# Feed-forward phase: last-tile residual and store path, and the spacing of the next tile's transposes

A Trainium2 kernel in raw Bass, reviewed for correctness before it was run.

## The reference

~~~python
import numpy as np
import jax
import jax.numpy as jnp
def _softmax(x, axis=-1):
    return jax.nn.softmax(x, axis=axis)
def _gelu(x):
    return jax.nn.gelu(x, approximate=True)
def _silu(x):
    return jax.nn.silu(x)
def _sigmoid(x):
    return jax.nn.sigmoid(x)
def _layernorm(x, axis=-1, eps=1e-05):
    m = jnp.mean(x, axis=axis, keepdims=True)
    v = jnp.var(x, axis=axis, keepdims=True)
    return (x - m) / jnp.sqrt(v + eps)
def _scatter_add(tgt, idx, src, axis=0):
    return tgt.at[idx].add(src)
def _segment_sum(src, seg, n):
    return jax.ops.segment_sum(src, seg, n)
kernel_name = 'mk_xattn_ffn_d1_seqx_r8_a2aa6d'
def setup_inputs(seed: int=0):
    np.random.seed(seed)
    _w = jnp.asarray
    def _rec_inputs():
        import jax
        import jax.numpy as jnp
        _rk = jax.random.key(seed)
        x = -0.0005207 + 1.001 * jax.random.normal(jax.random.fold_in(_rk, 1), (32, 64, 512), jnp.float32)
        _lenS = 64 - jax.random.randint(jax.random.fold_in(_rk, 7), (32,), 0, max(1, 64 // 4) + 1, jnp.int32)
        _lenS2 = 64 - jax.random.randint(jax.random.fold_in(_rk, 8), (32,), 0, max(1, 64 // 4) + 1, jnp.int32)
        _ctx_4096P = jax.random.normal(jax.random.fold_in(_rk, 11), (32, 16, 512), jnp.float32)
        _ctx_4096c = jax.random.dirichlet(jax.random.fold_in(_rk, 511), 0.3 * jnp.ones((16,), jnp.float32), (32, 64))
        _ctx_4096t = jnp.einsum('bsk,bkd->bsd', _ctx_4096c, _ctx_4096P)
        _ctx_4096t = _ctx_4096t * jax.lax.rsqrt(jnp.mean(jnp.square(_ctx_4096t)) + 1e-12) * 0.953939
        ctx_4096 = -0.00010331 + 0.999899 * (_ctx_4096t + 0.3 * jax.random.normal(jax.random.fold_in(_rk, 611), (32, 64, 512), jnp.float32))
        return (x, ctx_4096)
    x, ctx_4096 = _rec_inputs()
    def _L0_xattn_setup():
        import jax, jax.numpy as jnp
        import numpy as np
        import math
        HIDDEN = 512
        N_HEADS = 32
        HEAD_DIM = 128
        N_KV_HEADS = 4
        N_GROUPS = N_HEADS // N_KV_HEADS
        key = jax.random.key(seed)
        ks = jax.random.split(key, 6)
        B, NL, S = (8, 64, 512)
        latents = jax.random.normal(ks[0], (B, NL, HIDDEN), dtype=jnp.float32)
        context = jax.random.normal(ks[1], (B, S, HIDDEN), dtype=jnp.float32)
        scale = 1.0 / math.sqrt(HIDDEN)
        Wq = jax.random.normal(ks[2], (HIDDEN, N_HEADS * HEAD_DIM), dtype=jnp.float32) * scale
        Wk = jax.random.normal(ks[3], (HIDDEN, N_KV_HEADS * HEAD_DIM), dtype=jnp.float32) * scale
        Wv = jax.random.normal(ks[4], (HIDDEN, N_KV_HEADS * HEAD_DIM), dtype=jnp.float32) * scale
        Wo = jax.random.normal(ks[5], (N_HEADS * HEAD_DIM, HIDDEN), dtype=jnp.float32) * scale
        return {'latents': latents, 'context': context, 'Wq': Wq, 'Wk': Wk, 'Wv': Wv, 'Wo': Wo}
    _L0_xattn_all = _L0_xattn_setup()
    _L0_xattn_in = {k: v for k, v in _L0_xattn_all.items() if k in ('Wq', 'Wk', 'Wv', 'Wo')}
    del _L0_xattn_all
    def _L0_ffn_setup():
        import jax, jax.numpy as jnp
        import numpy as np
        DIM = 512
        INTER = 1792
        SPARSITY = 32
        RANK = 16
        key = jax.random.key(seed)
        ks = jax.random.split(key, 5)
        B, T = (32, 1)
        x = jax.random.normal(ks[0], (B, T, DIM), dtype=jnp.float32)
        c1_w = jax.random.normal(ks[1], (RANK, DIM), dtype=jnp.float32) * (1.0 / np.sqrt(DIM))
        c2_w = jax.random.normal(ks[2], (INTER, RANK), dtype=jnp.float32) * (1.0 / np.sqrt(RANK))
        w1 = jax.random.normal(ks[3], (INTER, DIM), dtype=jnp.float32) * (1.0 / np.sqrt(DIM))
        w2t = jax.random.normal(ks[4], (INTER, DIM), dtype=jnp.float32) * (1.0 / np.sqrt(INTER))
        return {'x': x, 'c1_w': c1_w, 'c2_w': c2_w, 'w1': w1, 'w2t': w2t}
    _L0_ffn_all = _L0_ffn_setup()
    _L0_ffn_in = {k: v for k, v in _L0_ffn_all.items() if k in ('c1_w', 'c2_w', 'w1', 'w2t')}
    del _L0_ffn_all
    return {'x': x, 'ctx_4096': ctx_4096, 'L0_xattn_Wq': _L0_xattn_in['Wq'], 'L0_xattn_Wk': _L0_xattn_in['Wk'], 'L0_xattn_Wv': _L0_xattn_in['Wv'], 'L0_xattn_Wo': _L0_xattn_in['Wo'], 'L0_ffn_c1_w': _L0_ffn_in['c1_w'], 'L0_ffn_c2_w': _L0_ffn_in['c2_w'], 'L0_ffn_w1': _L0_ffn_in['w1'], 'L0_ffn_w2t': _L0_ffn_in['w2t']}
def reference(x, ctx_4096, L0_xattn_Wq, L0_xattn_Wk, L0_xattn_Wv, L0_xattn_Wo, L0_ffn_c1_w, L0_ffn_c2_w, L0_ffn_w1, L0_ffn_w2t):
    import jax
    import jax.numpy as jnp
    def _L0_xattn_ref(latents, context, Wq, Wk, Wv, Wo):
        import jax, jax.numpy as jnp
        import numpy as np
        import math
        HIDDEN = 512
        N_HEADS = 32
        HEAD_DIM = 128
        N_KV_HEADS = 4
        N_GROUPS = N_HEADS // N_KV_HEADS
        b, q_len, _ = latents.shape
        kv_len = q_len + context.shape[1]
        hidden_states = jnp.concatenate([context, latents], axis=1)
        q = (latents @ Wq).reshape(b, q_len, N_KV_HEADS, N_GROUPS, HEAD_DIM)
        k = (hidden_states @ Wk).reshape(b, kv_len, N_KV_HEADS, HEAD_DIM)
        v = (hidden_states @ Wv).reshape(b, kv_len, N_KV_HEADS, HEAD_DIM)
        scale = 1.0 / math.sqrt(HEAD_DIM)
        scores = jnp.einsum('bqhgd,bkhd->bhgqk', q, k) * scale
        attn = jax.nn.softmax(scores.astype(jnp.float32), axis=-1).astype(q.dtype)
        out = jnp.einsum('bhgqk,bkhd->bqhgd', attn, v)
        out = out.reshape(b, q_len, N_HEADS * HEAD_DIM)
        return out @ Wo
    def _L0_ffn_ref(x, c1_w, c2_w, w1, w2t):
        import jax, jax.numpy as jnp
        import numpy as np
        DIM = 512
        INTER = 1792
        SPARSITY = 32
        RANK = 16
        B, T, M = x.shape
        xf = x.reshape(B * T, M)
        inter = xf @ c1_w.T @ c2_w.T
        n_blocks = INTER // SPARSITY
        blk = inter.reshape(B * T, n_blocks, SPARSITY)
        idx = jnp.argmax(blk, axis=-1) + jnp.arange(0, INTER, SPARSITY)
        w1_g = w1[idx]
        w2_g = w2t[idx]
        h = jax.nn.relu(jnp.einsum('bkm,bm->bk', w1_g, xf))
        out = jnp.einsum('bk,bkm->bm', h, w2_g)
        return out.reshape(B, T, M)
    x = x + _L0_xattn_ref(_layernorm(x, axis=-1), ctx_4096, L0_xattn_Wq, L0_xattn_Wk, L0_xattn_Wv, L0_xattn_Wo)
    x = x + _L0_ffn_ref(_layernorm(x, axis=-1), L0_ffn_c1_w, L0_ffn_c2_w, L0_ffn_w1, L0_ffn_w2t)
    return x
_drawn_inputs = setup_inputs
def setup_inputs(seed=0):
    import zlib
    import numpy as np
    out = dict(_drawn_inputs(seed))
    spreads = {}
    factors = {}
    for name, (base, spread) in spreads.items():
        noise = np.random.default_rng([zlib.crc32(name.encode()), seed]).standard_normal(out[name].shape)
        drawn = base * np.exp(spread * noise) if base else spread * noise
        out[name] = jnp.asarray(drawn.astype(out[name].dtype))
    for name, factor in factors.items():
        out[name] = (out[name] * factor).astype(out[name].dtype)
    return out
~~~

## The kernel before

This version passed the check below.

Parts that the change does not touch are left out, as marked.

~~~python
from contextlib import ExitStack
import concourse.bass as bass
from concourse import mybir
F32 = mybir.dt.float32
F32R = mybir.dt.float32r
BF16 = mybir.dt.bfloat16
ALU = mybir.AluOpType
ACT = mybir.ActivationFunctionType
AXIS = mybir.AxisListType
P = 128
B, L, D = 32, 64, 512
HEADS, GROUPS, DH = 32, 4, 128
HG = HEADS // GROUPS
KEYS = 2 * L
KC = D // P
TOKENS = B * L
INTER, SPARSE = 1792, 32
NI = INTER // P
EPS = 1e-5
KT = 4
NKT = B // KT
TB = 8
TT = TB * L
NT = B // TB
TC = TT // P
FN = 448
FQ = INTER // FN
FB = FN // SPARSE
RANK = 16
RANK_STEP = 32
# ... lines 31 to 34 left out
class Names:
    def __init__(self, nc, stack, phase):
        self.nc, self.stack, self.phase = nc, stack, phase
    def sb(self, name, shape, dtype=F32):
        return self.stack.enter_context(self.nc.sbuf_tensor(f"{self.phase}_{name}", shape, dtype))
    def ps(self, name, shape=(P, 512), dtype=F32):
        return self.stack.enter_context(self.nc.psum_tensor(f"{self.phase}_{name}", list(shape), dtype))
    def sem(self, name):
        return self.stack.enter_context(self.nc.semaphore(f"{self.phase}_{name}"))
def three_passes(nc, out, stationary, moving, start, stop):
    (sh, sl), (mh, ml) = stationary, moving
    nc.tensor.matmul(out, sh, mh, start=start, stop=False)
    nc.tensor.matmul(out, sh, ml, start=False, stop=False)
    return nc.tensor.matmul(out, sl, mh, start=False, stop=stop)
def inverse_root(nc, dve, var, std, guess, step, out, done, before):
# ... lines 50 to 54 left out
    dve.wait_ge(done, before + 3)
    nc.vector.scalar_tensor_tensor(out[:], step[:, 1], 1.5, guess[:], ALU.add, ALU.mult).then_inc(done, 1)
    dve.wait_ge(done, before + 4)
def set_identity(nc, pool, ident, ident_set, ident_done):
# ... lines 59 to 62 left out
class Shared:
    RAW = 4
# ... lines 65 to 102 left out
class Front:
    def __init__(self, nc, stack, shared, x1_d):
# ... lines 105 to 128 left out
        self.t_low = n.sem("t_low")
    def load(self, sp, T):
        sp.dma_start(self.x[:], self.x1_d[T]).then_inc(self.loaded, 16)
    def statistics(self, dve, T, c):
        if c == 0:
            dve.wait_ge(self.loaded, 16 * (T + 1))
        self.nc.vector.bn_stats(self.stats[:, c], self.x[:, c]).then_inc(self.stats_done, 1)
    def variance(self, dve, T):
# ... lines 137 to 143 left out
        dve.wait_ge(self.meanvar_done, T + 1)
        nc.vector.tensor_scalar(self.var[:], self.meanvar[:, :, 1], EPS, None, ALU.add).then_inc(self.var_done, 1)
    def root(self, act, T):
        act.wait_ge(self.var_done, T + 1)
# ... lines 148 to 154 left out
    def transpose(self, pe, T, c, banks):
        pe.wait_ge(self.norm_done, TC * (T + 1))
        wait(pe, self.xT_low, KC * T + c - 1)
        for i in range(TC):
            last = self.nc.tensor.transpose(banks[c % 2][:, i * P:(i + 1) * P], self.x[:, i, c * P:(c + 1) * P],
                                            self.shared.ident[:])
        last.then_inc(self.xT_done, 1)
    def high_xT(self, act, T, c, banks):
        act.wait_ge(self.xT_done, KC * T + c + 1)
        self.nc.scalar.activation(self.xT[:, 0, c], banks[c % 2][:], ACT.Copy).then_inc(self.xT_high, 1)
    def low_xT(self, dve, T, c, banks):
        dve.wait_ge(self.xT_high, KC * T + c + 1)
        self.nc.vector.tensor_tensor(self.xT[:, 1, c], banks[c % 2][:], self.xT[:, 0, c],
# ... lines 168 to 190 left out
def project_keys_values(nc, shared, wq_raw, x, ctxT, wq, wk, wv, kT_d, v_d, xnT_d):
    with ExitStack() as stack:
# ... lines 193 to 251 left out
        def _(sp):
            def load(pair, p):
                i = 2 * pair + p
                wait(sp, xn_done, i - 1)
# ... lines 256 to 304 left out
        def _(act):
# ... lines 306 to 314 left out
            def split(pair, p):
                i = 2 * pair + p
                act.wait_ge(xT_done, i + 1)
                for c in range(2):
                    nc.scalar.activation(h[:, p, 0, 2 * c:2 * c + 2, :, L:],
# ... lines 320 to 349 left out
        def _(dve):
            def layer_norm(pair, p):
# ... lines 352 to 362 left out
                dve.wait_ge(meanvar_done, i + 1)
                nc.vector.tensor_scalar(var[:], meanvar[:, :, 1], EPS, None, ALU.add).then_inc(var_done, 1)
                dve.wait_ge(std_done, i + 1)
                inverse_root(nc, dve, var, std, guess, step, rstd, rstd_step, 4 * i)
                wait(dve, xT_done, i)
                for r in range(2):
                    last = nc.vector.tensor_scalar(xn[:, r], x_in[:, p, r], meanvar[:, r, 0:1], rstd[:, r:r + 1],
# ... lines 370 to 399 left out
        def _(pe):
            def transpose(pair, p):
# ... lines 402 to 404 left out
                for c in range(KC):
                    for r in range(2):
                        last = nc.tensor.transpose(xT[c // 2][:, c % 2, r * P:(r + 1) * P],
                                                   xn[:, r, c * P:(c + 1) * P], ident[:])
                last.then_inc(xT_done, 1)
            def body(pair, p):
                i = 2 * pair + p
# ... lines 412 to 435 left out
def attend(nc, shared, wq_raw, front, x, wq, wo, c1, c2, w1, kT_d, v_d, xnT_d, x1_d):
    with ExitStack() as stack:
# ... lines 438 to 440 left out
        HALVES = 2
        ROOT_AT, XT_AT, T_AT = 0, 3, 7
# ... lines 443 to 495 left out
        def alternating(T, g):
            return isinstance(T, int) and T == 0 and g < 2
        def earlier(T, g, steps):
            return (T, g - steps) if g >= steps else (T - 1, g - steps + GROUPS)
        def draining(T, g, j, step):
            return j if isinstance(T, int) and (T, g) == (NT, step) else None
        def next_wo(T, g, j, c):
            first = isinstance(T, int) and (T, g, j) == (0, 1, 7)
            last = isinstance(T, int) and (T, g, j) == (NT, 1, 7)
            if last or not (c or first):
                return None
            number = HG * (GROUPS * T + g - 2) + j + 1
            head_group = (g - 2) % GROUPS if j < 7 else (g - 1) % GROUPS
            return number, head_group, (j + 1) % 8
        block = stack.enter_context(nc.Block())
        @block.sync
        def _(sp):
            def body(T, g, a, b, c):
                u = GROUPS * T + g
                if isinstance(T, int) and (T, g) == (NT, 0):
                    sp.wait_ge(x1_stored, 16)
                    front.load(sp, 0)
                    sp.wait_ge(wq_low, HG * GROUPS * NT)
                    sp.dma_start(wq_raw[:, 0], c1).then_inc(shared.c1_loaded, 16)
                    sp.dma_start(wq_raw[:, 1:], w1[:, :shared.W1_EARLY]).then_inc(shared.w1_loaded, 16)
                    sp.wait_ge(s_done, TB * (GROUPS * NT - 1))
                    sp.dma_start(c2_raw, c2).then_inc(shared.c2_loaded, 16)
                for j in range(HG):
                    slot = HG * u + j
                    first = isinstance(T, int) and T == 0
                    if a and j == 0 and g == 0 and not first:
                        load_xT(T, 0)
                    if a and not (first and slot < RAW):
                        wait(sp, wq_low, slot - RAW + 1)
                        shared.load_wq(sp, wq, wq_raw, HG * g + j)
# ... lines 531 to 559 left out
        def _(pool):
            def body(T, g, a, b, c):
                u = GROUPS * T + g
                for j in range(HG):
                    if a and not (isinstance(T, int) and u == 0 and j < 2):
                        pool.wait_ge(wq_high, HG * u + j + 1)
                        nc.gpsimd.tensor_tensor(wq_s[:, j % 2, 1], wq_raw[:, j % RAW], wq_s[:, j % 2, 0],
# ... lines 567 to 584 left out
        def _(act):
# ... lines 586 to 597 left out
            def high_o(T, g, j, b, c):
                if not (b if j else c):
                    return
                u = GROUPS * T + g
                og, oj = (earlier(T, g, 1)[1], j - 1) if j else (earlier(T, g, 2)[1], HG - 1)
                act.wait_ge(pv_done, HG * (u - 1) + j)
                if oj == 0:
# ... lines 605 to 607 left out
            def body(T, g, a, b, c):
                u = GROUPS * T + g
                steady = a and b and c
                late = a and b and not c
                for j in range(HG):
                    slot = HG * u + j
# ... lines 614 to 616 left out
                    filling = isinstance(T, int) and 0 < slot < 2 * HG
                    if a and not (isinstance(T, int) and slot <= 2 * HG):
                        high_wq(T, g, j)
                    if filling and b:
                        high_wq(0, (g * HG + j + 1) // HG, (j + 1) % HG)
                    if b:
                        act.wait_ge(max_done, batch + 1)
                        wait(act, prob_done, HALVES * batch)
                        for i in range(4):
                            last = nc.scalar.activation(e[:, i], s_ps[:, i], ACT.Exp, bias=negmax[:, i:i + 1],
                                                        accum_out=total[:, i:i + 1])
                            if i % 2:
                                last.then_inc(e_done, 1)
                    if not steady:
                        high_o(T, g, j, b, c)
                    if late and j >= 1:
                        copy_q(T, g, j - 1)
                    if b:
                        act.wait_ge(pT_done, batch + 1)
                        wait(act, pv_done, batch)
                        nc.scalar.activation(probT[:, 0], pT_ps[:], ACT.Copy).then_inc(pT_high, 1)
                    if filling and not b:
                        high_wq(0, (g * HG + j + 1) // HG, (j + 1) % HG)
                    after = next_wo(T, g, j, c)
                    if after:
                        number, _, head = after
                        act.wait_ge(wo_loaded[head % 2], 16 * (number // 2 + 1) if isinstance(number, int)
                                    else 16 * (4 * (u - 2) + (j + 1) // 2 + 1))
                        wait(act, wo_done, number - 1)
                        nc.scalar.activation(wo_s[:, head % 2, 0], wo_raw[:, head % 2], ACT.Copy).then_inc(wo_high, 1)
                    if a and (not late or j == HG - 1):
                        copy_q(T, g, j)
                    if c and g == 2 and j == 1 and not (isinstance(T, int) and T == 0):
                        store_x1(T)
                    last, final = draining(T, g, j, 0), draining(T, g, j, 1)
# ... lines 652 to 658 left out
                    if last == 1 + shared.W1_EARLY:
                        act.wait_ge(shared.c2_loaded, 16)
                        nc.scalar.activation(shared.c2_s, c2_raw, ACT.Copy).then_inc(shared.c2_high, 1)
                    if final == ROOT_AT:
                        front.root(act, 0)
                    if final in range(XT_AT, XT_AT + KC):
                        front.high_xT(act, 0, final - XT_AT, front_banks)
                    if final == T_AT:
                        front.high_t(act, 0, front_banks)
            def store_x1(T):
                act.wait_ge(acc_read, TC * T)
                act.dma_start(x1_d[T - 1], x1[:]).then_inc(x1_stored, 16)
            rounds(act, body)
            store_x1(NT)
        @block.vector
        def _(dve):
# ... lines 675 to 678 left out
            def low_o(T, g, j, b, c):
                if not (b if j else c):
                    return
                og, oj = (earlier(T, g, 1)[1], j - 1) if j else (earlier(T, g, 2)[1], HG - 1)
                dve.wait_ge(o_high, HG * (GROUPS * T + g - 1) + j)
                part = o[:, og % 2, :, :, oj * L:(oj + 1) * L]
                nc.vector.tensor_tensor(part[:, 1], o_ps[:].rearrange("p (h t) -> p h t", h=HG), part[:, 0],
                                        ALU.subtract).then_inc(o_low, 1)
            def body(T, g, a, b, c):
                u = GROUPS * T + g
                steady = a and b and c
                for j in range(HG):
# ... lines 691 to 695 left out
                    if b:
                        wait(dve, pT_done, batch)
                        for half in range(HALVES):
# ... lines 699 to 703 left out
                            nc.vector.tensor_tensor(prob[:, rows], e[:, rows],
                                                    inverse[:, rows].unsqueeze(2).to_broadcast([P, 2, KEYS]),
                                                    ALU.mult).then_inc(prob_done, 1)
                    if not steady:
                        low_o(T, g, j, b, c)
                        if b and j < HG - 1:
# ... lines 710 to 714 left out
                    if last == HG - 1:
                        dve.wait_ge(shared.c2_high, 1)
                        nc.vector.tensor_tensor(shared.c2_s[P // 2:P], c2_raw[P // 2:P], shared.c2_s[P // 2:P],
                                                ALU.subtract).then_inc(shared.c2_low, 1)
                    if final == ROOT_AT:
                        for chunk in range(TC):
                            front.statistics(dve, 0, chunk)
                        front.variance(dve, 0)
                        front.invert(dve, 0)
                        for chunk in range(TC):
                            front.apply(dve, 0, chunk)
                    if final in range(XT_AT, XT_AT + KC):
                        front.low_xT(dve, 0, final - XT_AT, front_banks)
                    if final == T_AT:
                        front.low_t(dve, 0, front_banks)
                if c and g == 1 and not (isinstance(T, int) and T == 0):
                    dve.wait_ge(x_loaded, 16 * T)
                    dve.wait_ge(wo_done, HG * (u - 1))
                    for i in range(TC):
                        nc.vector.tensor_tensor(x1[:, i], x1[:, i], acc[i][:], ALU.add).then_inc(acc_read, 1)
            rounds(dve, body)
        @block.tensor
        def _(pe):
# ... lines 738 to 754 left out
            def times_v(bT, bg, j):
# ... lines 756 to 759 left out
                wait(pe, o_low, batch)
                three_passes(nc, o_ps[:], [v[:, bg % 2, s, j] for s in range(2)],
                             [probT[:, s] for s in range(2)], True, True).then_inc(pv_done, 1)
            def project_q(T, g, j, chunks):
                u = GROUPS * T + g
                slot = HG * u + j
                if chunks[0] == 0:
                    pe.wait_ge(wq_low, slot + 1)
                    wait(pe, q_copied, slot - 1 if alternating(T, g) else slot)
                    if j == 0 and g % 2 == 0:
                        pe.wait_ge(xT_loaded[g // 2], 32 * (T + 1))
                for i in chunks:
                    last = three_passes(nc, q_bank(T, g, j)[:], [wq_s[:, j % 2, s, i] for s in range(2)],
                                        [xT[g // 2][:, s, i] for s in range(2)], i == 0, i == KC - 1)
                if chunks[-1] == KC - 1:
                    last.then_inc(q_done, 1)
            def project_out(T, g, cg, j, chunks):
# ... lines 777 to 779 left out
                if j == 0 and cg == 0 and chunks[0] == 0:
                    wait(pe, acc_read, TC * (T if g >= 2 else T - 1))
                for i in chunks:
                    if j == 0 and i == 0:
                        pe.wait_ge(o_low, HG * (u - 1) - 1)
                    if j == 0 and i == TC - 1:
                        pe.wait_ge(o_low, HG * (u - 1))
                    last = three_passes(nc, acc[i][:], [o[:, cg % 2, s, j, i * P:(i + 1) * P] for s in range(2)],
                                        [wo_s[:, j % 2, s] for s in range(2)],
                                        cg == 0 and j == 0, cg == GROUPS - 1 and j == HG - 1)
                if chunks[-1] == TC - 1:
                    last.then_inc(wo_done, 1)
            def body(T, g, a, b, c):
# ... lines 793 to 796 left out
                SPLIT = 2
                for j in range(HG):
                    batch = HG * (u - 1) + j
                    final = draining(T, g, j, 1)
                    if final in range(XT_AT, XT_AT + KC):
                        front.transpose(pe, 0, final - XT_AT, front_banks)
                    if final == T_AT:
                        pe.wait_ge(shared.c1_low, 1)
                        front.project_t(pe, 0, front_banks)
                    if not (a and b and c):
                        if b and j == 0:
                            scores(bT, bg, 0)
# ... lines 809 to 827 left out
def feed_forward(nc, shared, front, x1_d, w1, w2, out):
    with ExitStack() as stack:
# ... lines 830 to 842 left out
        hidden = n.sb("hidden", [P, NI, TT])
        used_s = n.sb("used_s", [P, 2, 2, TT], F32R)
        w1_raw = hidden
        acc = [n.ps(f"acc{c}") for c in range(TC)]
        h_ps = [n.ps(f"h{i}") for i in range(2)]
        m_ps = [n.ps(f"m{i}") for i in range(2)]
        cT_ps = m_ps[0][:].bitcast(BF16)[:, 0:TT]
        ident_bf_done = n.sem("ident_bf_done")
        leader_step = n.sem("leader_step")
        leader_done = n.sem("leader_done")
        w1_high, w1_low = shared.w1_high, shared.w1_low
        w2_high = n.sem("w2_high")
        w2_low = n.sem("w2_low")
        score_done = n.sem("score_done")
        top_done = n.sem("top_done")
        chosen_done = n.sem("chosen_done")
        h_done = n.sem("h_done")
        relu_done = n.sem("relu_done")
        cT_done = n.sem("cT_done")
        cT_copied = n.sem("cT_copied")
        mask_done = n.sem("mask_done")
        used_done = n.sem("used_done")
        used_high = n.sem("used_high")
        used_low = n.sem("used_low")
        out_done = n.sem("out_done")
        y_done = n.sem("y_done")
        w2_loaded = [n.sem(f"w2_loaded{i}") for i in range(2)]
        x_res_loaded = [n.sem(f"x_res_loaded{i}") for i in range(2)]
        y_stored = [n.sem(f"y_stored{i}") for i in range(2)]
        W1_LOADS = [3, 4, 5, 7, 10, NI]
        w1_loaded = [n.sem(f"w1_loaded{i}") for i in range(len(W1_LOADS) - 1)]
        EARLY, ROOT_AT, XT_AT, T_AT = 10, 4, 7, 10
        AHEAD = EARLY_W1
        BEHIND = 6
        X1_AT = 8
        def w1_parts(i, c):
            chunk = shared.w1_s[:, i] if i < EARLY_W1 else w1_later[:, i - EARLY_W1]
            return [chunk[:, s, c] for s in range(2)]
        def w1_load(i):
            return max(m for m in range(len(W1_LOADS) - 1) if W1_LOADS[m] <= i)
        def tiles(engine, body):
            body(0, True, False)
            with engine.Fori(1, NT - 1) as T:
                body(T, False, False)
            body(NT - 1, False, True)
        block = stack.enter_context(nc.Block())
        @block.sync
        def _(sp):
            def next_tile(T):
                sp.wait_ge(front.xT_done, KC * (T + 1))
                front.load(sp, T + 1)
            for m in range(len(W1_LOADS) - 1):
                at = slice(W1_LOADS[m], W1_LOADS[m + 1])
                sp.dma_start(w1_raw[:, at].rearrange("p i n -> p (i n)"),
                             w1[:, at].rearrange("p i c n -> p (i c n)")).then_inc(w1_loaded[m], 16)
            for i in range(NI):
                if i == 2:
                    next_tile(0)
                if i == X1_AT:
                    sp.wait_ge(shared.x1_stored, 16 * NT)
                wait(sp, w2_low, i - 1)
                sp.dma_start(raw[:, i % 2], w2[i * P:(i + 1) * P]).then_inc(w2_loaded[i % 2], 16)
            sp.wait_ge(w2_low, NI)
            def residual(T, c):
                if c < 2:
                    wait(sp, y_stored[c], 32 * T)
                else:
                    sp.wait_ge(y_stored[c % 2], 32 * T + 16)
                sp.dma_start(x_res[:, c % 2], x1_d[T, :, c]).then_inc(x_res_loaded[c % 2], 16)
            def store(T, c):
                sp.wait_ge(y_done, TC * T + c + 1)
                sp.dma_start(out[T, :, c], x_res[:, c % 2]).then_inc(y_stored[c % 2], 16)
            def body(T, first, last):
                if not first and not last:
                    next_tile(T)
                residual(T, 0)
                residual(T, 1)
                for c in range(TC):
                    store(T, c)
                    if c < 2:
                        residual(T, c + 2)
            tiles(sp, body)
            for i in range(2):
                sp.wait_ge(y_stored[i], 32 * NT)
        @block.gpsimd
        def _(pool):
            nc.gpsimd.memset(leader_f[:], -1.0).then_inc(leader_step, 1)
            pool.wait_ge(leader_step, 1)
            nc.gpsimd.affine_select(out=leader_f[:], in_=leader_f[:], compare_op=ALU.is_gt, fill=0.0, base=0,
                                    pattern=[[1, P]], channel_multiplier=-1).then_inc(leader_step, 1)
            pool.wait_ge(leader_step, 2)
            nc.gpsimd.affine_select(out=leader_f[:].rearrange("p (b s) -> p b s", s=SPARSE),
                                    in_=leader_f[:].rearrange("p (b s) -> p b s", s=SPARSE),
                                    compare_op=ALU.is_ge, fill=0.0, base=0,
                                    pattern=[[-SPARSE, P // SPARSE], [0, SPARSE]],
                                    channel_multiplier=1).then_inc(leader_step, 1)
            pool.wait_ge(leader_step, 3)
            nc.gpsimd.affine_select(out=leader_f[:], in_=leader_f[:], compare_op=ALU.not_equal, fill=1.0, base=0,
                                    pattern=[[-1, P]], channel_multiplier=1).then_inc(leader_step, 1)
            def low_w1(i):
                pool.wait_ge(w1_high, i + 1)
                nc.gpsimd.tensor_tensor(w1_later[:, i - EARLY_W1, 1], w1_raw[:, i].rearrange("p (c n) -> p c n", c=KC),
                                        w1_later[:, i - EARLY_W1, 0], ALU.subtract).then_inc(w1_low, 1)
            def low_w2(i):
                pool.wait_ge(w2_high, i + 1)
                nc.gpsimd.tensor_tensor(w2_s[:, i, 1], raw[:, i % 2], w2_s[:, i, 0], ALU.subtract).then_inc(w2_low, 1)
            for i in range(NI):
                if i + AHEAD < NI:
                    low_w1(i + AHEAD)
                if i >= BEHIND:
                    low_w2(i - BEHIND)
# ... lines 954 to 956 left out
        def _(act):
# ... lines 958 to 969 left out
            def high_used(T, i):
                number = NI * T + i
                act.wait_ge(used_done, number + 1)
                wait(act, out_done, number - 1)
                nc.scalar.activation(used_s[:, i % 2, 0], hidden[:, i], ACT.Copy).then_inc(used_high, 1)
            def body(T, first, last):
                for i in range(NI):
                    number = NI * T + i
                    if first:
                        if i + AHEAD < NI:
                            high_w1(i + AHEAD)
                        if i >= BEHIND:
                            high_w2(i - BEHIND)
                    act.wait_ge(h_done, number + 1)
                    wait(act, used_low, number - NI + 1)
                    nc.scalar.activation(hidden[:, i], h_ps[i % 2][:], ACT.Relu).then_inc(relu_done, 1)
                    if i == EARLY:
                        copy_chosenT(T, 0)
                    if i == EARLY + 1:
                        copy_chosenT(T, 1)
                        high_used(T, 0)
                    if i == EARLY + 2:
                        high_used(T, 1)
                for i in range(NI):
                    if i + 2 < NI:
                        copy_chosenT(T, i + 2)
                        high_used(T, i + 2)
                    if first and i < BEHIND:
                        high_w2(NI - BEHIND + i)
                    if last:
                        continue
                    if i == ROOT_AT:
                        front.root(act, T + 1)
                    if i in (XT_AT, XT_AT + 1):
                        for c in range(2 * (i - XT_AT), 2 * (i - XT_AT + 1)):
                            front.high_xT(act, T + 1, c, h_ps)
                    if i == T_AT:
                        act.wait_ge(score_done, TC * FQ * (T + 1))
                        front.high_t(act, T + 1, h_ps)
            tiles(act, body)
        @block.vector
        def _(dve):
            def choose(T, m):
                c, f = m // FQ, m % FQ
                number = TC * FQ * T + m
                scores = m_ps[m % 2][:, 0:FN].rearrange("p (b s) -> p b s", s=SPARSE)
                dve.wait_ge(score_done, number + 1)
                nc.vector.tensor_reduce(top[:, m % 2], scores, AXIS.X, ALU.max).then_inc(top_done, 1)
                dve.wait_ge(top_done, number + 1)
                if m == 0:
                    wait(dve, cT_done, NI * T)
                nc.vector.tensor_tensor(chosen[:, c, f * FN:(f + 1) * FN].rearrange("p (b s) -> p b s", s=SPARSE), scores,
                                        top[:, m % 2].unsqueeze(2).to_broadcast([P, FB, SPARSE]),
                                        ALU.is_equal).then_inc(chosen_done, 1)
            def use(T, i):
                number = NI * T + i
                dve.wait_ge(relu_done, NI * T + max(i, EARLY + i + 1 if i < 2 else NI))
                dve.wait_ge(mask_done, number + 1)
                nc.vector.scalar_tensor_tensor(hidden[:, i], m_ps[1][:], 0.0, hidden[:, i], ALU.max,
                                               ALU.mult).then_inc(used_done, 1)
                dve.wait_ge(used_high, number + 1)
                nc.vector.tensor_tensor(used_s[:, i % 2, 1], hidden[:, i], used_s[:, i % 2, 0],
                                        ALU.subtract).then_inc(used_low, 1)
            def add_x(T, chunks):
                for c in chunks:
                    dve.wait_ge(x_res_loaded[c % 2], 32 * T + 16 * (c // 2 + 1))
                    nc.vector.tensor_tensor(x_res[:, c % 2], x_res[:, c % 2], acc[c][:], ALU.add).then_inc(y_done, 1)
            def body(T, first, last):
                for i in range(NI):
                    if i < TC * FQ // 2:
                        choose(T, 2 * i)
                        choose(T, 2 * i + 1)
                    if i == TC * FQ // 2 and not first:
                        add_x(T - 1, (2, 3))
                    if i in (EARLY + 1, EARLY + 2):
                        use(T, i - EARLY - 1)
                for i in range(NI):
                    if i + 2 < NI:
                        use(T, i + 2)
                    if last:
                        continue
                    if i < TC:
                        front.statistics(dve, T + 1, i)
                    if i == ROOT_AT - 1:
                        front.variance(dve, T + 1)
                    if i == ROOT_AT + 1:
                        front.invert(dve, T + 1)
                    if i in (ROOT_AT + 1, ROOT_AT + 2):
                        for c in range(2 * (i - ROOT_AT - 1), 2 * (i - ROOT_AT)):
                            front.apply(dve, T + 1, c)
                    if i in (XT_AT, XT_AT + 1):
                        for c in range(2 * (i - XT_AT), 2 * (i - XT_AT + 1)):
                            front.low_xT(dve, T + 1, c, h_ps)
                    if i == T_AT:
                        front.low_t(dve, T + 1, h_ps)
                dve.wait_ge(out_done, NI * (T + 1))
                add_x(T, (0, 1))
                if last:
                    add_x(T, (2, 3))
            nc.vector.tensor_copy(ident_bf[:], ident[:]).then_inc(ident_bf_done, 1)
            dve.wait_ge(leader_step, 4)
            nc.vector.tensor_copy(leader[:], leader_f[:]).then_inc(leader_done, 1)
            tiles(dve, body)
        @block.tensor
        def _(pe):
            def score(T, m):
                c, f = m // FQ, m % FQ
                number = TC * FQ * T + m
                wait(pe, chosen_done, number - 1)
                nc.tensor.matmul(m_ps[m % 2][:, 0:FN], t_s[:, c * P:(c + 1) * P], c2_s[:, f * FN:(f + 1) * FN],
                                 start=True, stop=True).then_inc(score_done, 1)
            def transpose_chosen(T, i):
                number = NI * T + i
                wait(pe, cT_copied, number)
                for c in range(TC):
                    last = nc.tensor.transpose(cT_ps[:, c * P:(c + 1) * P], chosen[:, c, i * P:(i + 1) * P], ident_bf[:])
                last.then_inc(cT_done, 1)
            def mask(T, i):
                number = NI * T + i
                pe.wait_ge(cT_copied, number + 1)
                wait(pe, used_done, number)
                nc.tensor.matmul(m_ps[1][:], leader[:], chosenT[:], start=True, stop=True).then_inc(mask_done, 1)
            def down(T, i, first):
                number = NI * T + i
                pe.wait_ge(used_low, number + 1)
                if first:
                    pe.wait_ge(w2_low, i + 1)
                if i == 0:
                    wait(pe, y_done, TC * T)
                for c in range(TC):
                    last = three_passes(nc, acc[c][:], [used_s[:, i % 2, s, c * P:(c + 1) * P] for s in range(2)],
                                        [w2_s[:, i, s] for s in range(2)], i == 0, i == NI - 1)
                last.then_inc(out_done, 1)
            def body(T, first, last):
                pe.wait_ge(front.t_low, 2 * (T + 1))
                wait(pe, used_done, NI * T)
                for i in range(NI):
                    number = NI * T + i
                    if first:
                        pe.wait_ge(w1_low, i + 1)
                    wait(pe, relu_done, number - 1)
                    for half in range(2):
                        if i < TC * FQ // 2:
                            score(T, 2 * i + half)
                        for c in range(KC // 2 * half, KC // 2 * (half + 1)):
                            last_mm = three_passes(nc, h_ps[i % 2][:], w1_parts(i, c),
                                                   [xT[:, s, c] for s in range(2)], c == 0, c == KC - 1)
                    last_mm.then_inc(h_done, 1)
                    if i == EARLY:
                        pe.wait_ge(chosen_done, TC * FQ * (T + 1))
                        if first:
                            pe.wait_ge(ident_bf_done, 1)
                        transpose_chosen(T, 0)
                    if i == EARLY + 1:
                        if first:
                            pe.wait_ge(leader_done, 1)
                        mask(T, 0)
                        transpose_chosen(T, 1)
                    if i == EARLY + 2:
                        mask(T, 1)
                for i in range(NI):
                    if i + 2 < NI:
                        transpose_chosen(T, i + 2)
                    down(T, i, first)
                    if not last:
                        if i in (XT_AT, XT_AT + 1):
                            for c in range(2 * (i - XT_AT), 2 * (i - XT_AT + 1)):
                                front.transpose(pe, T + 1, c, h_ps)
                        if i == T_AT:
                            front.project_t(pe, T + 1, h_ps)
                    if i + 2 < NI:
                        mask(T, i + 2)
            tiles(pe, body)
def build(nc, x, ctxT, wq, wk, wv, wo, c1, c2, w1, w2, out):
    kT_d = nc.dram_tensor("kT_d", [GROUPS, P, NKT, KT * KEYS], F32, kind="Internal").ap()
    v_d = nc.dram_tensor("v_d", [GROUPS, 2, P, NKT, KT, DH], F32, kind="Internal").ap()
    xnT_d = nc.dram_tensor("xnT_d", [2, NT, P, KC, 2, KT, L], F32, kind="Internal").ap()
    x1_d = nc.dram_tensor("x1_d", [NT, P, TC, D], F32, kind="Internal").ap()
    with ExitStack() as stack:
        shared = Shared(nc, stack)
        front = Front(nc, stack, shared, x1_d)
        with nc.sbuf_tensor("wq_raw", [P, shared.RAW, KC, DH], F32) as wq_raw:
            project_keys_values(nc, shared, wq_raw, x, ctxT, wq, wk, wv, kT_d, v_d, xnT_d)
            attend(nc, shared, wq_raw, front, x, wq, wo, c1, c2, w1, kT_d, v_d, xnT_d, x1_d)
        feed_forward(nc, shared, front, x1_d, w1, w2, out)
def kernel(x, ctx_4096, L0_xattn_Wq, L0_xattn_Wk, L0_xattn_Wv, L0_xattn_Wo,
           L0_ffn_c1_w, L0_ffn_c2_w, L0_ffn_w1, L0_ffn_w2t):
    import numpy as np
    import concourse.bacc as bacc
    from concourse.bass_utils import run_bass_kernel_spmd
    x, ctx, wq, wk, wv, wo, c1, c2, w1, w2 = (np.asarray(a) for a in (
        x, ctx_4096, L0_xattn_Wq, L0_xattn_Wk, L0_xattn_Wv, L0_xattn_Wo,
        L0_ffn_c1_w, L0_ffn_c2_w, L0_ffn_w1, L0_ffn_w2t))
    c1_at = np.zeros((P, KC, P), c1.dtype)
    c2_at = np.zeros((P, INTER), c2.dtype)
# ... lines 1165 to 1179 left out
    aps = [nc.dram_tensor(name, list(a.shape), mybir.dt.from_np(a.dtype), kind="ExternalInput").ap()
           for name, a in arrays.items()]
    out = nc.dram_tensor("out", [TOKENS, D], F32, kind="ExternalOutput").ap()
    build(nc, *aps, out.rearrange("(t c p) d -> t p c d", c=TC, p=P))
    result = run_bass_kernel_spmd(nc, [arrays], core_ids=[0]).results[0]["out"]
    return result.reshape(B, L, D)
~~~

## The change

The change shortens the tail of the feed-forward phase. For the last token tile, the whole residual is loaded early into the now idle `front.x`. The four accumulators are then added and stored one by one as each bank's final matmul completes, signalled by a new `acc_done` and drained through `y_last_stored`. It also spreads the next tile's four transposes over four down-projection steps, one per step, and moves the rank projection to step 12, so PE, ACT and DVE wait less on each other.

~~~diff
--- before.py
+++ after.py
@@ -867,12 +867,14 @@
         out_done = n.sem("out_done")
         y_done = n.sem("y_done")
         w2_loaded = [n.sem(f"w2_loaded{i}") for i in range(2)]
         x_res_loaded = [n.sem(f"x_res_loaded{i}") for i in range(2)]
+        acc_done = n.sem("acc_done")
+        y_last_stored = n.sem("y_last_stored")
         y_stored = [n.sem(f"y_stored{i}") for i in range(2)]
         W1_LOADS = [3, 4, 5, 7, 10, NI]
         w1_loaded = [n.sem(f"w1_loaded{i}") for i in range(len(W1_LOADS) - 1)]
-        EARLY, ROOT_AT, XT_AT, T_AT = 10, 4, 7, 10
+        EARLY, ROOT_AT, XT_AT, T_AT = 10, 4, 7, 12
         AHEAD = EARLY_W1
         BEHIND = 6
         X1_AT = 8
         def w1_parts(i, c):
@@ -912,9 +914,16 @@
             def store(T, c):
                 sp.wait_ge(y_done, TC * T + c + 1)
                 sp.dma_start(out[T, :, c], x_res[:, c % 2]).then_inc(y_stored[c % 2], 16)
             def body(T, first, last):
-                if not first and not last:
+                if last:
+                    sp.wait_ge(front.xT_done, KC * NT)
+                    front.load(sp, T)
+                    for c in range(TC):
+                        sp.wait_ge(y_done, TC * T + c + 1)
+                        sp.dma_start(out[T, :, c], front.x[:, c]).then_inc(y_last_stored, 16)
+                    return
+                if not first:
                     next_tile(T)
                 residual(T, 0)
                 residual(T, 1)
                 for c in range(TC):
@@ -922,9 +931,10 @@
                     if c < 2:
                         residual(T, c + 2)
             tiles(sp, body)
             for i in range(2):
-                sp.wait_ge(y_stored[i], 32 * NT)
+                sp.wait_ge(y_stored[i], 32 * (NT - 1))
+            sp.wait_ge(y_last_stored, 16 * TC)
         @block.gpsimd
         def _(pool):
             nc.gpsimd.memset(leader_f[:], -1.0).then_inc(leader_step, 1)
             pool.wait_ge(leader_step, 1)
@@ -999,11 +1009,10 @@
                     if last:
                         continue
                     if i == ROOT_AT:
                         front.root(act, T + 1)
-                    if i in (XT_AT, XT_AT + 1):
-                        for c in range(2 * (i - XT_AT), 2 * (i - XT_AT + 1)):
-                            front.high_xT(act, T + 1, c, h_ps)
+                    if i in range(XT_AT, XT_AT + KC):
+                        front.high_xT(act, T + 1, i - XT_AT, h_ps)
                     if i == T_AT:
                         act.wait_ge(score_done, TC * FQ * (T + 1))
                         front.high_t(act, T + 1, h_ps)
             tiles(act, body)
@@ -1056,17 +1065,20 @@
                         front.invert(dve, T + 1)
                     if i in (ROOT_AT + 1, ROOT_AT + 2):
                         for c in range(2 * (i - ROOT_AT - 1), 2 * (i - ROOT_AT)):
                             front.apply(dve, T + 1, c)
-                    if i in (XT_AT, XT_AT + 1):
-                        for c in range(2 * (i - XT_AT), 2 * (i - XT_AT + 1)):
-                            front.low_xT(dve, T + 1, c, h_ps)
+                    if i in range(XT_AT, XT_AT + KC):
+                        front.low_xT(dve, T + 1, i - XT_AT, h_ps)
                     if i == T_AT:
                         front.low_t(dve, T + 1, h_ps)
-                dve.wait_ge(out_done, NI * (T + 1))
-                add_x(T, (0, 1))
                 if last:
-                    add_x(T, (2, 3))
+                    dve.wait_ge(front.loaded, 16 * (NT + 1))
+                    for c in range(TC):
+                        dve.wait_ge(acc_done, c + 1)
+                        nc.vector.tensor_tensor(front.x[:, c], front.x[:, c], acc[c][:], ALU.add).then_inc(y_done, 1)
+                else:
+                    dve.wait_ge(out_done, NI * (T + 1))
+                    add_x(T, (0, 1))
             nc.vector.tensor_copy(ident_bf[:], ident[:]).then_inc(ident_bf_done, 1)
             dve.wait_ge(leader_step, 4)
             nc.vector.tensor_copy(leader[:], leader_f[:]).then_inc(leader_done, 1)
             tiles(dve, body)
@@ -1088,19 +1100,22 @@
                 number = NI * T + i
                 pe.wait_ge(cT_copied, number + 1)
                 wait(pe, used_done, number)
                 nc.tensor.matmul(m_ps[1][:], leader[:], chosenT[:], start=True, stop=True).then_inc(mask_done, 1)
-            def down(T, i, first):
+            def down(T, i, first, last):
                 number = NI * T + i
                 pe.wait_ge(used_low, number + 1)
                 if first:
                     pe.wait_ge(w2_low, i + 1)
                 if i == 0:
                     wait(pe, y_done, TC * T)
                 for c in range(TC):
-                    last = three_passes(nc, acc[c][:], [used_s[:, i % 2, s, c * P:(c + 1) * P] for s in range(2)],
+                    last_mm = three_passes(nc, acc[c][:], [used_s[:, i % 2, s, c * P:(c + 1) * P] for s in range(2)],
                                         [w2_s[:, i, s] for s in range(2)], i == 0, i == NI - 1)
-                last.then_inc(out_done, 1)
+                    if last and i == NI - 1:
+                        last_mm.then_inc(acc_done, 1)
+                if not (last and i == NI - 1):
+                    last_mm.then_inc(out_done, 1)
             def body(T, first, last):
                 pe.wait_ge(front.t_low, 2 * (T + 1))
                 wait(pe, used_done, NI * T)
                 for i in range(NI):
@@ -1129,13 +1144,12 @@
                         mask(T, 1)
                 for i in range(NI):
                     if i + 2 < NI:
                         transpose_chosen(T, i + 2)
-                    down(T, i, first)
+                    down(T, i, first, last)
                     if not last:
-                        if i in (XT_AT, XT_AT + 1):
-                            for c in range(2 * (i - XT_AT), 2 * (i - XT_AT + 1)):
-                                front.transpose(pe, T + 1, c, h_ps)
+                        if i in range(XT_AT, XT_AT + KC):
+                            front.transpose(pe, T + 1, i - XT_AT, h_ps)
                         if i == T_AT:
                             front.project_t(pe, T + 1, h_ps)
                     if i + 2 < NI:
                         mask(T, i + 2)
~~~

## The check

The check is the build for the chip, then a run in the instruction-level simulator with its race detector on. The run must end, and the outputs must be finite and agree with the reference within bounds. The ways it can end:

A. it passes
B. a data race: two accesses to the same memory (SBUF, PSUM or DRAM) that nothing orders, a PSUM bank conflict among them
C. a semaphore race: a wait that different increments can meet, or an increment or clear that is not ordered with a wait and can change what the wait sees
D. deadlock or hang: instructions wait on each other for ever, whether the build finds the cycle, the simulator stops, or the run times out
E. NaN or inf turns up in an output or on the way
F. wrong values: finite, but they differ from the reference by more than the check allows
G. a read of memory that was never written or still holds another tile's data, or an access out of bounds
H. the build refuses the kernel: no space, an operand or instruction that the hardware rules do not allow, or a check of the builder such as low-precision accumulation
I. the chip stops the program with an error

## The review, before the run

The constants are NT=4, TC=4, KC=4 and NI=14. `tiles` runs T=0, a loop over T=1 and 2, then T=3 as last.

**Reuse of `front.x` (highest risk).** Tile 3's rows are loaded by `next_tile(2)`, used by DVE statistics and `apply`, and read by PE transposes during T=2. The new load sits behind `sp.wait_ge(front.xT_done, KC * NT)`, which is 16. `xT_done` rises four per tile for tiles 0 to 3, so 16 means the last transpose has read the buffer. Those transposes waited on `norm_done`, so the DVE work on the buffer is ordered as well. This is the chain `next_tile` already relied on. `x1_d` was complete at `sp.wait_ge(shared.x1_stored, 16 * NT)`.

**`front.loaded`.** Loads of tiles 0, 1, 2 and 3 plus the extra one make five, or 80. DVE waits for `16 * (NT + 1)` = 80. The fifth load is issued only after the statistics wait for 64 has passed, so two loads never share the count in flight.

**`acc_done` and PSUM.** On T=3, i=13 each `acc[c]` group ends with one increment, and DVE waits for `c + 1`. PE matmuls complete in order, so the count identifies the accumulator. Each `acc` is a [128, 512] fp32 tensor, exactly one bank. DVE therefore reads bank c while PE writes a different one. No PE write to `acc` follows.

**`out_done`.** It now totals 55 instead of 56. The remaining waits are ACT's `number - 1`, at most 54, and DVE's `NI * (T + 1)` for T up to 2, at most 42. DVE no longer waits for 56. Renaming the local to `last_mm` keeps the new `last` parameter from being overwritten.

**`y_done` and stores.** At T=3, i=8 DVE runs `add_x(2, (2, 3))`, reaching 12. The last four adds give 13 to 16, and SP waits for `TC * T + c + 1`, the same numbers. PE's `wait(pe, y_done, TC * T)` is still met at 12. `y_stored[i]` receives two stores for each of three tiles, 96 = `32 * (NT - 1)`. `y_last_stored` receives 4 × 16 and is read only at its full total.

**SP order.** SP reaches the extra load after `store(2, 3)`, which needs `y_done` 12. DVE produces that in T=3's first loop, before it waits for 80, so there is no cycle.

**Spread transposes (least trust).** Chunk c now runs at i = 7+c on all three engines.
- PE transpose c needs `xT_low` of chunk c−2. DVE finishes chunk 0 at i=7 and PE needs it at i=9; chunk 1 is finished at i=8 and needed at i=10.
- At i=7 DVE first runs `use(T, 9)`, which needs `mask(T, 9)`. PE issues that at i=7 after transpose 0, whose own wait is already met.
- ACT runs `copy_chosenT(9)`, `high_used(9)`, then `high_xT(0)`, matching DVE's order.
- `norm_done` is complete after DVE's i=6, before i=7.

No cycle appears. The `h_ps` banks are free by then, because `down(T, 7)` waits for `used_low`, whose producer waited for every relu of the tile.

**T_AT = 12.** `project_t` follows all four chunks; DVE lows chunk 3 at i=10. This resembles the attend phase, where the projection step also follows the last transpose step. The next tile's first matmul into `h_ps` is held by `pe.wait_ge(front.t_low, 2 * (T + 1))`. ACT still waits for all scores before it overwrites `t_s`. The bodies of `project_t`, `high_t` and `low_t` are not shown, but their calling order is unchanged.

**Shapes, dtype, capacity, numerics.** `front.x` is [P, TC, D], like `x1_d[T]`. It is loaded by a non-casting SP DMA from fp32, so storing it to fp32 `out` is legal. The add has one SBUF and one PSUM input, as before. No SBUF or PSUM is added, only two semaphores. The sum is the same arithmetic.

Chances: A 92%, B 2%, C 1%, D 2%, E 0.5%, F 1%, G 0.5%, H 1%, I 0%.

Forecast: A.

## The result

The version passed the check.

## Which parts matter

Each of these was run through the same check:

- the change without its part at lines 874 to 916 (from `EARLY, ROOT_AT, XT_AT, T_AT = 10, 4, 7, 10`) of the kernel before: deadlocked ("DeadlockException: Deadlock detected! / simulate(): machine quiescent with 34 timeline(s) still parked — deadlock: /   core 0 I-10544: parked on DeviceAcquire { device: Engine { engine: PE, component: WAIT_STAGE }, role: OTHER, parts: DeviceParts { mask: 65535, mode: 0 } }")
- the change without its part at lines 926 to 926 (from `sp.wait_ge(y_stored[i], 32 * NT)`) of the kernel before: deadlocked ("DeadlockException: Deadlock detected! / simulate(): machine quiescent with 5 timeline(s) still parked — deadlock: /   core 0 I-11760: parked on SemWait { wait: SyncWait { sync_type: semaphore, id: 97, ant_name: Some("barrier_Pool_Activation_PE_DVE_SP_release"), wait_mode: sem_ge_imm, wait_value: Some(1), wait_reg: None }, receive_overhead_ns: 4 }")
- the change without its part at lines 1003 to 1068 (from `if i in (XT_AT, XT_AT + 1):`) of the kernel before: deadlocked ("DeadlockException: Deadlock detected! / simulate(): machine quiescent with 7 timeline(s) still parked — deadlock: /   core 0 I-10510: parked on SemWait { wait: SyncWait { sync_type: semaphore, id: 198, ant_name: Some("ff_cT_copied"), wait_mode: sem_ge_imm, wait_value: Some(12), wait_reg: None }, receive_overhead_ns: 12 }")

## Why

**Same step on three engines.** PE, ACT and DVE each walk the second `for i in range(NI)` loop in program order. Chunk c of the next tile now belongs to i = 7+c on all three: `front.transpose(pe, T + 1, i - XT_AT, h_ps)`, `front.high_xT(act, T + 1, i - XT_AT, h_ps)` and the matching `low_xT`.

The run without lines 1003 to 1068 shows why they must move together. ACT and DVE then kept pairs at i = 7 and 8 while PE stayed spread. At i = 8 ACT runs `copy_chosenT(T, 10)`, `high_used(T, 10)`, `high_xT` of chunk 2, then `high_xT` of chunk 3.

Chunk 3's transpose is in PE's i = 10. Before it, at the end of PE's i = 9, comes `mask(T, 11)`, which waits for `cT_copied` 12 on tile 0. The twelfth copy, `copy_chosenT(T, 11)`, is in ACT's i = 9, behind the blocked `high_xT`. Each waits for the other. The tool names `ff_cT_copied` with value 12, which fits. That run also restored the old DVE tail, but this stall comes earlier.

**`T_AT = 12`.** In one PE step the order is `down`, `front.transpose`, `front.project_t`, `mask(T, i + 2)`. In one DVE step it is `use(T, i + 2)`, then `low_xT`.

With `T_AT` at 10, PE would reach `project_t` needing chunk 3's low half. DVE makes that half in its i = 10, behind `use(T, 12)`. That needs `mask(T, 12)`, which PE issues after `project_t`. At 12 this mask was issued two steps earlier, so DVE's split of chunk 3 no longer waits for anything that PE issues after `project_t`.

The run without lines 874 to 916 deadlocked with a PE instruction parked on `WAIT_STAGE`, which fits this cycle. The body of `project_t` is left out, so its wait is inferred. That run also restored the old SP body, so DVE's wait for `front.loaded` 80 could not be met either. The run does not separate the two, though in the second case no wait in PE's own tile code after the `y_done` 12 wait would hold it. Setting only `T_AT` back was not run. By the code, 11 would also come after `mask(T, 12)`; not run.

**`front.x` used again.** The extra load follows `sp.wait_ge(front.xT_done, KC * NT)`, after the last transpose of that buffer. It is also behind `store(2, 3)`, whose `y_done` 12 comes from DVE after all its work on tile 3's front. DVE's final add waits for 80, that is five loads of 16. SP stores only after `y_done` 13 to 16.

**Counts at the end.** Three tiles now use each `y_stored`, at 32 per tile, so 96 arrives and `32 * (NT - 1)` asks for 96. The run with the old `32 * NT` asked for 128 and deadlocked. The listed timeline is parked on a barrier whose name includes SP, which fits SP never reaching it. Tile 3's four stores give 64 on `y_last_stored`.

**Accumulators.** On tile 3, i = 13, each `acc[c]` finishes with one `acc_done`, and DVE waits for `c + 1`. `out_done` then ends at 55, while the highest remaining wait in the printed code is ACT's 54.

The new name `last_mm` matters. With `last` reassigned in `down`, the condition would no longer test the tile, and earlier tiles would lose their fourteenth `out_done`. That slip was not run, nor was the `acc_done` part removed alone.

## On a chip

The final adds read `acc[c]` on VectorE while TensorE writes a later accumulator. The Trainium skill's PSUM page makes two engines in one bank and quadrant at once an error, and each [128, 512] fp32 accumulator fills one 2 KiB bank, so by the code they stay apart. Whether the tail is shorter on a chip rests on nothing shown.

## The review in hindsight

The forecast was right. What decided it was counting the spread transposes by step on all three engines ("Chunk c now runs at i = 7+c on all three engines") together with the totals 80, 96 and 55. The review also put its least trust in the spread transposes, where the run without lines 1003 to 1068 jammed.

One real weakness is the treatment of `T_AT`. The review noted that chunk 3 is split at i = 10, then leaned on a likeness, "This resembles the attend phase". Its conclusion for 12 held, but it did not place `project_t` against the `mask(T, i + 2)` that PE issues after it and the `use(T, i + 2)` that DVE runs before `low_xT`. Those lines are printed, and they show by counting that 10 would close a cycle, on the inferred wait in `project_t`. The review's check of `mask(T, 9)` at i = 7 was the same kind of count and could have been repeated for `mask(T, 12)` and the projection step.

## What to carry to other kernels

When a handshake between in-order engines moves to another loop step, move every party in the same change and write out each engine's order within the step. A wait placed before an unrelated signal can close a cycle through a third operation, as chunk 3's copy and the chosen-mask copy did in the partial run. When the last trip takes a different path, recount every final wait: one total left at its old value hung the kernel.
